# A change to a kernel

A Trainium2 kernel in Tile for eight cores. Each change is traced through the code before it is run; then its result is given, and at the end why.

## The inputs

From the reference program:

~~~python
kernel_name = 'mk_conv_seq_d2_conv_nhwc192_b73fcd'
~~~

The reference program's inputs, by name, type and shape, before any split over the cores:

~~~text
x: bfloat16 [16, 56, 56, 192]
L0_conv_ln1_w: bfloat16 [192]
L0_conv_ln1_b: bfloat16 [192]
L0_conv_qkv_w: bfloat16 [192, 576]
L0_conv_qkv_b: bfloat16 [576]
L0_conv_proj_w: bfloat16 [192, 192]
L0_conv_proj_b: bfloat16 [192]
L0_conv_ln2_w: bfloat16 [192]
L0_conv_ln2_b: bfloat16 [192]
L0_conv_mlp_w1: bfloat16 [192, 768]
L0_conv_mlp_b1: bfloat16 [768]
L0_conv_mlp_w2: bfloat16 [768, 192]
L0_conv_mlp_b2: bfloat16 [192]
L1_conv_x_proj_weight: bfloat16 [4, 44, 192]
L1_conv_dt_projs_weight: bfloat16 [4, 192, 12]
L1_conv_dt_projs_bias: bfloat16 [4, 192]
L1_conv_A_logs: bfloat16 [768, 16]
L1_conv_Ds: bfloat16 [768]
L1_conv_ln_weight: bfloat16 [192]
L1_conv_ln_bias: bfloat16 [192]
~~~

## The kernel

This version passes the check below.

~~~python
import math
from contextlib import ExitStack
import concourse.bass as bass
from concourse import mybir
from concourse.masks import make_identity
F32 = mybir.dt.float32
I32 = mybir.dt.int32
I16 = mybir.dt.int16
BF = mybir.dt.bfloat16
AF = mybir.ActivationFunctionType
OP = mybir.AluOpType
AX = mybir.AxisListType
ET = mybir.EngineType
C = 192
L = 3136
CH = 784
NS = 16
G = 2
LO, HI = slice(0, 64), slice(64, 128)
ALL = slice(0, 128)
def input_shard_spec():
    return {"x": (("core_a", "core_b", "hbm"), None, None, None)}
def kernel(tc, ins, outs):
    Kern(tc, tc.nc, ins, outs[0]).build()
class Kern:
    def __init__(self, tc, nc, ins, out):
        self.tc, self.nc, self.ins, self.out = tc, nc, ins, out
        self.upfront = True
        self.rot = 0
        self.rows_done = 0
    def mm(self, out, lhsT, rhs, start=True, stop=True, **kw):
        self.nc.tensor.matmul(out, lhsT=lhsT, rhs=rhs, start=start, stop=stop, **kw)
    def bank(self, dt=F32):
        return self.psm.tile([128, 512 if dt == F32 else 1024], dt, tag="m", name="pm")
    def acopy(self, out, in_, scale=1.0, bias=None):
        if bias is None:
            self.nc.scalar.activation(out, in_, AF.Copy, scale=scale)
        else:
            self.nc.scalar.activation(out, in_, AF.Identity, scale=scale, bias=bias)
    def ecopy(self, out, in_, bias=None):
        if not self.upfront:
            self.acopy(out, in_, bias=bias)
        elif bias is None:
            self.nc.vector.tensor_copy(out, in_)
        else:
            self.nc.vector.tensor_scalar(out, in_, bias, None, OP.add)
    def build(self):
        tc, nc = self.tc, self.nc
        with ExitStack() as es:
            ec = es.enter_context
            self.cst = ec(tc.tile_pool(name="cst", bufs=1))
            self.dram = ec(tc.tile_pool(name="dram", bufs=1, space=bass.MemoryType.DRAM))
            ec(tc.manual_schedule(engines={ET.PE, ET.Activation, ET.DVE, ET.Pool}))
            self.sp = ec(tc.tile_pool(name="prep", bufs=1))
            self.idf = self.cst.tile([128, 128], F32, name="idf")
            make_identity(nc, self.idf[:])
            psum = tc.tile_pool(name="psum", bufs=8, space=bass.MemoryType.PSUM)
            self.psm = psum.__enter__()
            self.open_l0(4)
            self.setup_first()
            self.plan()
            g0 = self.preps[0]
            rows = [(img, wi) for img in range(2) for wi in (7, 0, 1, 2, 3, 4, 5, 6)]
            gens, self.rest = [self.l0(*r) for r in rows[:-4]], rows[-4:]
            self.interleave(gens, 4, [self.setup_layer0(), self.setup_scan(), self.wait_for_rows(g0)], apart=6)
            for _ in g0:
                pass
            self.ready = 1
            self.close_l0()
            psum.__exit__(None, None, None)
            self.upfront = False
            self.psm = ec(tc.tile_pool(name="psm", bufs=2, space=bass.MemoryType.PSUM))
            self.psb = ec(tc.tile_pool(name="psb", bufs=1, space=bass.MemoryType.PSUM))
            self.ss = ec(tc.tile_pool(name="scan", bufs=1, reuse_waits="tile"))
            for i in range(2):
                self.yN.append(self.ss.tile([128, L], BF, name="yN0") if i == 0 else self.xT[0])
                self.yX.append(self.ss.tile([128, L], BF, name="yX0") if i == 0 else self.xU[0])
            self.yU.append(self.ss.tile([128, L], BF, name="yU0"))
            self.scan_phase(ec)
    def interleave(self, gens, width, extra=(), apart=0):
        gens, extra = list(gens), list(extra)
        live, since = [], apart
        while gens or live or extra:
            if extra and next(extra[0], "end") == "end":
                extra.pop(0)
            since += 1
            while gens and len(live) < width and since >= apart:
                live.append(gens.pop(0))
                since = 0
            live = [g for g in live if next(g, "end") != "end"]
    def wait_for_rows(self, gen):
        while self.rows_done < 3:
            yield
        yield from gen
    def setup_first(self):
        nc, ins, cst = self.nc, self.ins, self.cst
        self.loads = {}
        for wi in (7, 0, 1, 2, 3)[:4]:
            self.load(0, wi)
        w = self.w = lambda n: ins[n][:]
        names = ["ln1w", "ln1b", "ln2w", "ln2b", "projb", "b2"]
        full = ["L0_conv_ln1_w", "L0_conv_ln1_b", "L0_conv_ln2_w", "L0_conv_ln2_b", "L0_conv_proj_b", "L0_conv_mlp_b2"]
        vr = self.lp.tile([18, 192], BF, name="vr")
        for i, n in enumerate(full):
            nc.scalar.dma_start(out=vr[i:i + 1, :], in_=w(n).unsqueeze(0))
        nc.scalar.dma_start(out=vr[6:9, :], in_=w("L0_conv_qkv_b").rearrange("(a c) -> a c", a=3))
        nc.scalar.dma_start(out=vr[9:13, :], in_=w("L1_conv_Ds").rearrange("(a c) -> a c", a=4))
        nc.scalar.dma_start(out=vr[13:17, :], in_=w("L1_conv_dt_projs_bias"))
        nc.scalar.dma_start(out=vr[17:18, :], in_=w("L1_conv_ln_weight").unsqueeze(0))
        names += ["qb", "kb", "vb"] + ["D%d" % k for k in range(4)] + ["dtb%d" % k for k in range(4)] + ["lnw"]
        self.vr = vr
        b1r = self.lp.tile([6, 128], BF, name="b1r")
        nc.scalar.dma_start(out=b1r[:], in_=w("L0_conv_mlp_b1").rearrange("(a c) -> a c", a=6))
        self.b1r = b1r
        vb = cst.tile([128, 2, 18], BF, name="vb")
        vf = cst.tile([128, 2, 18], F32, name="vf")
        b1f = cst.tile([128, 6], F32, name="b1f")
        self.vbt, self.vft, self.b1f = vb, vf, b1f
        col = lambda n: (0 if n[-1] == "L" else 1, names.index(n[:-1]))
        self.vb = lambda n, sl=ALL: vb[sl, col(n)[0], col(n)[1]:col(n)[1] + 1]
        self.vf = lambda n, sl=ALL: vf[sl, col(n)[0], col(n)[1]:col(n)[1] + 1]
        q = w("L0_conv_qkv_w")
        self.qkvl = cst.tile([128, 576], BF, name="qkvl")
        self.qkvu = cst.tile([128, 576], BF, name="qkvu")
        nc.vector.memset(self.qkvu[HI, :], 0.0)
        for t, r, e in ((self.qkvl, slice(0, 128), nc.sync), (self.qkvu[LO, :], slice(128, 192), nc.scalar)):
            e.dma_start(out=t[:, 0:192], in_=q[r, 0:192])
            e.dma_start(out=t[:, 192:256], in_=q[r, 320:384])
            e.dma_start(out=t[:, 256:384], in_=q[r, 192:320])
            e.dma_start(out=t[:, 384:576], in_=q[r, 384:576])
        p = w("L0_conv_proj_w")
        self.prl = cst.tile([128, 256], BF, name="prl")
        self.pru = cst.tile([128, 256], BF, name="pru")
        nc.vector.memset(self.pru[HI, :], 0.0)
        for t, r in ((self.prl, slice(0, 128)), (self.pru[LO, :], slice(128, 192))):
            nc.sync.dma_start(out=t[:, 0:192], in_=p[r, :])
            nc.sync.dma_start(out=t[:, 192:256], in_=p[r, 128:192])
        w1 = w("L0_conv_mlp_w1")
        self.w1l = cst.tile([128, 768], BF, name="w1l")
        self.w1u = cst.tile([128, 768], BF, name="w1u")
        nc.vector.memset(self.w1u[HI, :], 0.0)
        nc.sync.dma_start(out=self.w1l[:], in_=w1[0:128, :])
        nc.scalar.dma_start(out=self.w1u[LO, :], in_=w1[128:192, :])
        w2 = w("L0_conv_mlp_w2").rearrange("(a p) c -> p a c", p=128)
        self.w2 = cst.tile([128, 6, 256], BF, name="w2")
        nc.sync.dma_start(out=self.w2[:, :, 0:192], in_=w2)
        nc.scalar.dma_start(out=self.w2[:, :, 192:256], in_=w2[:, :, 128:192])
        self.xw = self.lp.tile([44, 4, 192], BF, name="xw")
        nc.sync.dma_start(out=self.xw[:], in_=w("L1_conv_x_proj_weight").rearrange("k c d -> c k d"))
        self.dwl = self.lp.tile([128, 4, 12], BF, name="dwl")
        self.dwu = self.lp.tile([64, 4, 12], BF, name="dwu")
        dw = w("L1_conv_dt_projs_weight")
        nc.sync.dma_start(out=self.dwl[:], in_=dw[:, 0:128, :].rearrange("k d r -> d k r"))
        nc.sync.dma_start(out=self.dwu[:], in_=dw[:, 128:192, :].rearrange("k d r -> d k r"))
        self.alg = self.lp.tile([128, 6, 16], BF, name="alg")
        al = w("L1_conv_A_logs").rearrange("(k d) n -> d k n", k=4)
        nc.sync.dma_start(out=self.alg[:, 0:4], in_=al[0:128])
        for j in range(2):
            for e, sl in enumerate((LO, HI)):
                nc.sync.dma_start(out=self.alg[sl, 4 + j], in_=al[128:192, 2 * j + e])
        self.lnbrow = cst.tile([128, 192], BF, name="lnbrow")
        nc.gpsimd.memset(self.lnbrow[:], 0.0)
        nc.sync.dma_start(out=self.lnbrow[0:1, :], in_=w("L1_conv_ln_bias").unsqueeze(0))
        idf = self.idf
        ident = self.ident = cst.tile([128, 128], BF, name="ident")
        nc.vector.tensor_copy(ident[:], idf[:])
        self.mhalf = cst.tile([98, 4], F32, name="mhalf")
        nc.vector.memset(self.mhalf[:], -0.5)
        self.id56 = cst.tile([128, 56], BF, name="id56")
        nc.vector.tensor_copy(self.id56[LO, :], ident[LO, 0:56])
        nc.vector.tensor_copy(self.id56[HI, :], ident[HI, 64:120])
        self.ones = cst.tile([128, 128], BF, name="ones")
        nc.vector.memset(self.ones[:], 1.0)
        cl = self.cl = cst.tile([128, 256], BF, name="cl")
        cu = cst.tile([128, 256], BF, name="cu")
        nc.vector.memset(cl[:], -1.0)
        nc.vector.memset(cu[:], -1.0)
        nc.vector.tensor_scalar(cl[:, 0:128], idf[:], 192.0, -1.0, OP.mult, OP.add)
        for c0 in (128, 192):
            nc.vector.tensor_scalar(cu[LO, c0:c0 + 64], idf[LO, 0:64], 192.0, -1.0, OP.mult, OP.add)
            nc.vector.tensor_scalar(cu[HI, c0:c0 + 64], idf[HI, 64:128], 192.0, -1.0, OP.mult, OP.add)
        self.cun = cst.tile([128, 256], BF, name="cun")
        self.cux = cst.tile([128, 256], BF, name="cux")
        for t, sl, z in ((self.cun, LO, HI), (self.cux, HI, LO)):
            nc.vector.tensor_copy(t[sl, :], cu[sl, :])
            nc.vector.memset(t[z, :], 0.0)
        self.onesu = cst.tile([128, 1], BF, name="onesu")
        nc.vector.memset(self.onesu[LO, :], 1.0)
        nc.vector.memset(self.onesu[HI, :], 0.0)
        self.row1 = cst.tile([128, 98], BF, name="row1")
        nc.vector.memset(self.row1[:], 0.0)
        nc.vector.memset(self.row1[0:1, :], 1.0)
        self.bias = cst.tile([128, 12], F32, name="bias")
        self.xT = [cst.tile([128, L], BF, name="xT%d" % i) for i in range(2)]
        self.xU = [cst.tile([128, L], BF, name="xU%d" % i) for i in range(2)]
        self.yN, self.yX, self.yU = [], [], []
        self.u = [self.sp.tile([128, 7, 2, 64], BF, name="u%d" % i) for i in range(3)]
        self.upar = 0
        self.dc = [self.sp.tile([128, 7, 2, 64], BF, name="dc%d" % i) for i in range(2)]
        self.uT = [self.sp.tile([128, 7, 2, 128], BF, name="uT%d" % i) for i in range(4)]
        self.utpar = 0
        self.uTbusy = [False] * 4
        self.A = cst.tile([128, 6, 16], F32, name="A")
        self.dtb = cst.tile([128, 6], F32, name="dtb")
        self.wdcl = cst.tile([128, 4, 128], BF, name="wdcl")
        self.wdcu = cst.tile([128, 4, 128], BF, name="wdcu")
        self.wdt = cst.tile([128, 4, 256], BF, name="wdt")
        self.diagD = cst.tile([128, 2, 128], BF, name="diagD")
        self.diagW = cst.tile([128, 2, 128], BF, name="diagW")
        self.carry = [cst.tile([128, NS], F32, name="carry%d" % t) for t in range(3)]
    def setup_layer0(self):
        nc = self.nc
        ident, qkvl, qkvu, bias = self.ident, self.qkvl, self.qkvu, self.bias
        p = self.bank(BF)
        nc.tensor.transpose(p[:, 0:18], self.vr[:, 0:128], ident[0:18, 0:18])
        nc.tensor.transpose(p[LO, 18:36], self.vr[:, 128:192], ident[0:18, 0:18])
        nc.tensor.transpose(p[HI, 18:36], self.vr[:, 128:192], ident[0:18, 0:18])
        nc.tensor.transpose(p[:, 36:42], self.b1r[:, :], ident[0:6, 0:6])
        nc.vector.tensor_copy(self.vbt[:].rearrange("p a b -> p (a b)"), p[:, 0:36])
        nc.vector.tensor_copy(self.vft[:].rearrange("p a b -> p (a b)"), p[:, 0:36])
        nc.vector.tensor_copy(self.b1f[:], p[:, 36:42])
        yield
        scale = (C // 6) ** -0.5
        pt = self.bank()
        j = [0]
        def fold(wl, wu, c0, m, vl, vu):
            o = pt[0:m, j[0]:j[0] + 1]
            j[0] += 1
            self.mm(o, wl[:, c0:c0 + m], vl, True, False)
            self.mm(o, wu[:, c0:c0 + m], vu, False, True)
            return o
        bl, bu = self.vb("ln1bL"), self.vb("ln1bU")
        bbf = self.cst.tile([128, 2], BF, name="bbf")
        nc.vector.memset(bbf[HI, 1:2], 0.0)
        o = [fold(qkvl, qkvu, c0, m, bl, bu) for c0, m in ((0, 128), (128, 128), (256, 128), (384, 128), (512, 64))]
        nc.vector.tensor_scalar(bias[:, 0:1], o[0], self.vf("qbL"), scale, OP.add, OP.mult)
        nc.vector.tensor_scalar(bias[LO, 1:2], o[1][LO], self.vf("qbU", LO), scale, OP.add, OP.mult)
        nc.vector.tensor_scalar(bias[HI, 1:2], o[1][HI], self.vf("kbU", HI), None, OP.add)
        nc.vector.tensor_scalar(bias[:, 2:3], o[2], self.vf("kbL"), None, OP.add)
        nc.vector.tensor_scalar(bbf[:, 0:1], o[3], self.vf("vbL"), None, OP.add)
        nc.vector.tensor_scalar(bbf[LO, 1:2], o[4], self.vf("vbU", LO), None, OP.add)
        for d, n, sl in ((qkvl, "ln1wL", ALL), (qkvu, "ln1wU", ALL)):
            nc.vector.tensor_scalar(d[:, 0:192], d[:, 0:192], self.vf(n, sl), scale, OP.mult, OP.mult)
            nc.vector.tensor_scalar(d[:, 192:576], d[:, 192:576], self.vf(n, sl), None, OP.mult)
        yield
        o = [fold(self.prl, self.pru, c0, 128, bbf[:, 0:1], bbf[:, 1:2]) for c0 in (0, 128)]
        nc.vector.tensor_scalar(bias[:, 4:5], o[0], self.vf("projbL"), None, OP.add)
        nc.vector.tensor_scalar(bias[:, 5:6], o[1], self.vf("projbU"), None, OP.add)
        bl, bu = self.vb("ln2bL"), self.vb("ln2bU")
        j0 = j[0]
        for i in range(6):
            fold(self.w1l, self.w1u, i * 128, 128, bl, bu)
        nc.vector.tensor_tensor(bias[:, 6:12], pt[:, j0:j0 + 6], self.b1f[:], OP.add)
        nc.vector.tensor_scalar(self.w1l[:], self.w1l[:], self.vf("ln2wL"), None, OP.mult)
        nc.vector.tensor_scalar(self.w1u[:], self.w1u[:], self.vf("ln2wU"), None, OP.mult)
        yield
    def setup_scan(self):
        nc, ident, idf = self.nc, self.ident, self.idf
        for t in (self.wdcl, self.wdcu, self.wdt, *self.u, *self.dc, *self.uT):
            nc.gpsimd.memset(t[:], 0.0)
        for k in range(4):
            p = self.bank(BF)
            nc.tensor.transpose(p[:, 0:44], self.xw[:, k, 0:128], ident[0:44, 0:44])
            nc.tensor.transpose(p[LO, 64:108], self.xw[:, k, 128:192], ident[0:44, 0:44])
            nc.tensor.transpose(p[HI, 64:108], self.xw[:, k, 128:192], ident[0:44, 0:44])
            nc.tensor.transpose(p[0:12, 128:256], self.dwl[:, k, :], ident[:, :])
            nc.tensor.transpose(p[0:12, 256:320], self.dwu[:, k, :], ident[LO, LO])
            yield
            us = LO if k % 2 == 0 else HI
            for o, ps, wdc in ((0, ALL, self.wdcl), (64, us, self.wdcu)):
                nc.vector.tensor_copy(wdc[ps, k, 0:12], p[ps, o:o + 12])
                nc.vector.tensor_copy(wdc[ps, k, 32:48], p[ps, o + 28:o + 44])
                nc.vector.tensor_copy(wdc[ps, k, 64:80], p[ps, o + 12:o + 28])
            nc.vector.tensor_copy(self.wdt[0:12, k, 0:128], p[0:12, 128:256])
            o = 128 if k % 2 == 0 else 192
            nc.vector.tensor_copy(self.wdt[0:12, k, o:o + 64], p[0:12, 256:320])
            yield
        nc.scalar.activation(self.A[:], self.alg[:], AF.Exp)
        nc.vector.tensor_scalar(self.A[:], self.A[:], -1.0, None, OP.mult)
        nc.vector.tensor_copy(self.dtb[:, 0:4], self.vft[:, 0, 13:17])
        for j in range(2):
            nc.vector.tensor_copy(self.dtb[LO, 4 + j:5 + j], self.vf("dtb%dU" % (2 * j), LO))
            nc.vector.tensor_copy(self.dtb[HI, 4 + j:5 + j], self.vf("dtb%dU" % (2 * j + 1), HI))
        dsum = self.cst.tile([128, 2], F32, name="dsum")
        nc.vector.tensor_reduce(dsum[:], self.vft[:, :, 9:13], axis=AX.X, op=OP.add)
        nc.vector.memset(self.diagD[:, 1], 0.0)
        nc.vector.tensor_scalar(self.diagD[:, 0], idf[:], dsum[:, 0:1], None, OP.mult)
        nc.vector.tensor_scalar(self.diagD[LO, 1], idf[LO, :], dsum[LO, 1:2], None, OP.mult)
        nc.vector.memset(self.diagW[:, 1], 0.0)
        nc.vector.tensor_scalar(self.diagW[:, 0], idf[:], self.vf("lnwL"), None, OP.mult)
        nc.vector.tensor_scalar(self.diagW[LO, 1], idf[LO, :], self.vf("lnwU", LO), None, OP.mult)
        yield
    def open_l0(self, n):
        self._l0 = self.tc.tile_pool(name="l0_%d" % n, bufs=1, **({} if n > 1 else {"reuse_waits": "tile"}))
        self.lp = lp = self._l0.__enter__()
        self.lb = n
        self.l0par = 0
        self.qwl = [lp.tile([128, 8, 64], BF, name="qwl%d" % i) for i in range(n)]
        self.qku = [lp.tile([128, 8, 64], BF, name="qku%d" % i) for i in range(n)]
        self.kel = [lp.tile([128, 4, 8, 49], BF, name="kel%d" % i) for i in range(n)]
        self.keu = [lp.tile([128, 2, 8, 49], BF, name="keu%d" % i) for i in range(n)]
        self.oeu = [lp.tile([128, 7, 59], BF, name="oeu%d" % i) for i in range(n)]
        for i in range(n):
            for t in (self.qwl[i], self.qku[i], self.kel[i], self.keu[i], self.oeu[i]):
                self.nc.gpsimd.memset(t[:], 0.0)
    def close_l0(self):
        self._l0.__exit__(None, None, None)
    def load(self, img, wi):
        nc = self.nc
        x = self.ins["x"]
        h0 = (7 * wi + 3) % 56
        xt = self.lp.tile([98, 4, 256], BF, tag="xt", name="xt", bufs=2 if self.lb == 1 else self.lb)
        for d, f in ((slice(0, 192), slice(0, 192)), (slice(192, 256), slice(128, 192))):
            if wi < 7:
                src = x[img, h0:h0 + 7].rearrange("h w c -> (h w) c").rearrange("(q p) c -> p q c", p=98)
                nc.sync.dma_start(out=xt[:, :, d], in_=src[:, :, f])
            else:
                sa = x[img, 52:56].rearrange("h w c -> (h w) c")[:, f]
                sb = x[img, 0:3].rearrange("h w c -> (h w) c")[:, f]
                nc.sync.dma_start(out=xt[:, 0:2, d], in_=sa[0:196].rearrange("(q p) c -> p q c", p=98))
                nc.sync.dma_start(out=xt[0:28, 2, d], in_=sa[196:224])
                nc.sync.dma_start(out=xt[28:98, 2, d], in_=sb[0:70])
                nc.sync.dma_start(out=xt[:, 3, d], in_=sb[70:168])
        self.loads[(img, wi)] = xt
    def rstd(self, var, scale, eps, n4=4):
        nc, lp = self.nc, self.lp
        v = lp.tile([98, 4], F32, tag="lv", name="lv", bufs=self.lb)
        rt = lp.tile([98, 4], F32, tag="lr", name="lr", bufs=self.lb)
        nc.scalar.activation(v[:], var, AF.Copy, scale=scale, bias=eps)
        yield
        nc.gpsimd.tensor_tensor(rt[:], v[:], self.mhalf[:], OP.pow)
        yield
        return rt
    def ln(self, terms, outl, outu, rdt=BF):
        nc, lp = self.nc, self.lp
        xcl = lp.tile([128, 392], BF, tag="xnl", name="xcl", bufs=self.lb)
        xcu = lp.tile([128, 392], BF, tag="xnu", name="xcu", bufs=self.lb)
        sl = lp.tile([128, 392], BF, tag="sql", name="sql", bufs=self.lb)
        su = lp.tile([128, 392], BF, tag="squ", name="squ", bufs=self.lb)
        for xc, s, cs in ((xcl, sl, slice(0, 128)), (xcu, su, slice(128, 256))):
            p = self.bank()
            for i, (kind, ap) in enumerate(terms):
                wt = {"l": self.cl, "n": self.cun, "x": self.cux}[kind]
                self.mm(p[:, 0:392], wt[:, cs], ap, i == 0, i == len(terms) - 1)
            yield
            self.acopy(xc[:], p[:, 0:392], scale=1.0 / 192.0)
            nc.scalar.activation(s[:], p[:, 0:392], AF.Square, scale=1.0 / 192.0)
        yield
        p = self.bank()
        for q in range(4):
            qs = slice(98 * q, 98 * q + 98)
            self.mm(p[0:98, q:q + 1], sl[:, qs], self.ones[:, 0:1], True, False)
            self.mm(p[0:98, q:q + 1], su[:, qs], self.onesu[:, :], False, True)
        yield
        rt = yield from self.rstd(p[0:98, 0:4], 1.0 / 192.0, 1e-5)
        p = self.bank()
        for q in range(4):
            self.mm(p[:, 98 * q:98 * q + 98], rt[:, q:q + 1].broadcast_to([98, 128]), self.idf[0:98, 0:98])
        yield
        r = lp.tile([128, 392], rdt, tag="rr", name="rr", bufs=self.lb)
        self.acopy(r[:], p[:, 0:392])
        yield
        e = nc.gpsimd if rdt == BF else nc.vector
        e.tensor_mul(outl, xcl[:], r[:])
        e.tensor_mul(outu, xcu[:], r[:])
        yield
    def l0(self, img, wi, nxt=None):
        nc, lp = self.nc, self.lp
        B1, B2 = self.lb, 2 * self.lb
        h0 = (7 * wi + 3) % 56
        if (img, wi) not in self.loads:
            self.load(img, wi)
            yield
        xt = self.loads.pop((img, wi))
        st = lp.tile([98, 4, 6], F32, tag="st", name="st", bufs=B1)
        mv = lp.tile([98, 4, 2], F32, tag="mv", name="mv", bufs=B1)
        for q in range(4):
            nc.vector.bn_stats(st[:, q], xt[:, q, 0:192])
        for q in range(4):
            nc.vector.bn_aggr(mv[:, q], st[:, q])
        p = self.bank(BF)
        for q in range(4):
            nc.tensor.transpose(p[:, q * 98:(q + 1) * 98], xt[:, q, 0:128], self.ident[0:98, 0:98])
        for q in range(4):
            nc.tensor.transpose(p[:, 392 + q * 98:392 + (q + 1) * 98], xt[:, q, 128:256], self.ident[0:98, 0:98])
        yield
        xl = lp.tile([128, 392], BF, tag="xl", name="xl", bufs=B1)
        xu = lp.tile([128, 392], BF, tag="xu", name="xu", bufs=B1)
        self.ecopy(xl[:], p[:, 0:392])
        self.ecopy(xu[:], p[:, 392:784])
        rt = yield from self.rstd(mv[:, :, 1], 1.0, 1e-5)
        xn = xt
        for q in range(4):
            nc.vector.tensor_scalar(xn[:, q], xt[:, q], mv[:, q, 0:1], rt[:, q:q + 1], OP.subtract, OP.mult)
        yield
        p = self.bank(BF)
        for q in range(4):
            nc.tensor.transpose(p[:, q * 98:(q + 1) * 98], xn[:, q, 0:128], self.ident[0:98, 0:98])
        for q in range(4):
            nc.tensor.transpose(p[:, 392 + q * 98:392 + (q + 1) * 98], xn[:, q, 128:256], self.ident[0:98, 0:98])
        yield
        xnl = lp.tile([128, 8, 49], BF, tag="xnl", name="xnl", bufs=B1)
        xnu = lp.tile([128, 8, 49], BF, tag="xnu", name="xnu", bufs=B1)
        for dst, o in ((xnl, 0), (xnu, 392)):
            a3 = p[:, o:o + 392].rearrange("p (r w) -> p r w", w=56)
            d4 = dst[:].rearrange("p j (r c) -> p r j c", c=7)
            self.ecopy(d4[:, :, 0:7], a3[:, :, 3:52].rearrange("p r (j c) -> p r j c", c=7))
            self.ecopy(d4[:, :, 7, 0:4], a3[:, :, 52:56])
            self.ecopy(d4[:, :, 7, 4:7], a3[:, :, 0:3])
        yield
        if nxt is not None:
            self.load(*nxt)
        par = self.l0par % self.lb
        self.l0par += 1
        qwl, qku, kel, keu, oeu = self.qwl[par], self.qku[par], self.kel[par], self.keu[par], self.oeu[par]
        fl = xnl[:].rearrange("p j q -> p (j q)")
        fu = xnu[:].rearrange("p j q -> p (j q)")
        kl = lp.tile([128, 8, 49], BF, tag="sql", name="kl", bufs=B1)
        def proj(c0):
            p = self.bank()
            self.mm(p[:, 0:392], self.qkvl[:, c0:c0 + 128], fl, True, False)
            self.mm(p[:, 0:392], self.qkvu[:, c0:c0 + 128], fu, False, True)
            return p[:, 0:392].rearrange("p (j q) -> p j q", q=49)
        a = proj(128)
        yield
        self.acopy(qku[:, :, 0:49], a, bias=self.bias[:, 1:2])
        a = proj(256)
        yield
        for h in range(2):
            nc.sync.dma_start(out=keu[32 * h:32 * h + 32, h], in_=qku[64 + 32 * h:96 + 32 * h, :, 0:49])
        self.acopy(kl[:], a, bias=self.bias[:, 2:3])
        a = proj(0)
        yield
        for h in range(4):
            nc.sync.dma_start(out=kel[32 * h:32 * h + 32, h], in_=kl[32 * h:32 * h + 32])
        self.acopy(qwl[:, :, 0:49], a, bias=self.bias[:, 0:1])
        oel = lp.tile([128, 7, 59], BF, tag="oel", name="oel", bufs=B1)
        H = lp.tile([128, 2892], BF, tag="H", name="H", bufs=B1)
        vs = [H[0:49, 384 * i:384 * i + 384] for i in range(2)]
        prs = [H[:, 768 + 294 * i:768 + 294 * i + 294].rearrange("p (h k) -> p h k", h=6) for i in range(2)]
        pTs = [H[0:49, 1356 + 768 * i:1356 + 768 * i + 768] for i in range(2)]
        def mm_v(j):
            p = self.bank()
            for e in range(2):
                o = p[0:49, e * 192:(e + 1) * 192]
                self.mm(o, xnl[:, j + e, :], self.qkvl[:, 384:576], True, False)
                self.mm(o, xnu[:, j + e, :], self.qkvu[:, 384:576], False, True)
            return p
        def ev_v(p, i):
            self.acopy(vs[i], p[0:49, 0:384])
            return vs[i].rearrange("p (e c) -> p e c", e=2)
        def mm_s(j):
            p = self.bank()
            for e in range(2):
                sl = slice(64 * e, 64 * e + 64)
                self.mm(p[sl, 0:196], qwl[:, j + e, :], kel[:, :, j + e, :])
                self.mm(p[sl, 196:294], qku[:, j + e, :], keu[:, :, j + e, :])
            return p
        def ev_max(p):
            nm = lp.tile([128, 6], F32, tag="nm", name="nm", bufs=B2)
            nc.vector.tensor_reduce(nm[:], p[:, 0:294].rearrange("p (h k) -> p h k", h=6), axis=AX.X, op=OP.max, negate=True)
            return nm
        def ev_exp(p, nm, i):
            s3 = p[:, 0:294].rearrange("p (h k) -> p h k", h=6)
            pr = prs[i]
            for h in range(6):
                nc.scalar.activation(pr[:, h], s3[:, h], AF.Exp, bias=nm[:, h:h + 1])
            return pr
        def norm(pr):
            es = lp.tile([128, 6], F32, tag="es", name="es", bufs=B2)
            nc.vector.tensor_reduce(es[:], pr, axis=AX.X, op=OP.add)
            nc.vector.reciprocal(es[:], es[:])
            nc.gpsimd.tensor_mul(pr, pr, es[:].unsqueeze(2).broadcast_to([128, 6, 49]))
        def mm_t(pr):
            p = self.bank(BF)
            for h in range(6):
                nc.tensor.transpose(p[0:49, h * 128:(h + 1) * 128], pr[:, h], self.ident[:, :])
            return p
        def ev_t(p, i):
            self.ecopy(pTs[i], p[0:49, 0:768])
            return pTs[i].rearrange("p (h q) -> p h q", h=6)
        def mm_o(p, i, v, pT):
            for h in range(6):
                sl = slice(32 * (h % 4), 32 * (h % 4) + 32)
                for e in range(2):
                    c0 = 256 * (h // 4) + 128 * i + 64 * e
                    self.mm(p[sl, c0:c0 + 49], v[:, e, 32 * h:32 * h + 32], pT[:, h, 64 * e:64 * e + 49])
        for j in (0, 4):
            p = mm_v(j)
            yield
            va = ev_v(p, 0)
            p = mm_s(j)
            yield
            nm = ev_max(p)
            yield
            pa = ev_exp(p, nm, 0)
            p = mm_v(j + 2)
            yield
            vb_ = ev_v(p, 1)
            norm(pa)
            p = mm_s(j + 2)
            yield
            nm = ev_max(p)
            yield
            pb = ev_exp(p, nm, 1)
            p = mm_t(pa)
            yield
            ta = ev_t(p, 0)
            norm(pb)
            yield
            p = mm_t(pb)
            yield
            tb = ev_t(p, 1)
            yield
            p = self.bank()
            mm_o(p, 0, va, ta)
            mm_o(p, 1, vb_, tb)
            yield
            c0 = 7 * j + 3
            for dst, sl, o in ((oel, ALL, 0), (oeu, LO, 256)):
                src = p[sl, o:o + 256].rearrange("p (a q) -> p a q", a=4)[:, :, 0:49].rearrange("p a (r c) -> p a r c", c=7)
                self.ecopy(dst[sl, :, c0:c0 + 28].rearrange("p r (a c) -> p a r c", c=7), src)
        yield
        nc.gpsimd.tensor_copy(oel[:, :, 0:3], oel[:, :, 56:59])
        nc.gpsimd.tensor_copy(oeu[:, :, 0:3], oeu[:, :, 56:59])
        yield
        x1l = lp.tile([128, 392], BF, tag="x1l", name="x1l", bufs=B1)
        x1u = lp.tile([128, 392], BF, tag="x1u", name="x1u", bufs=B1)
        for x1, x0, c0, b in ((x1l, xl, 0, 4), (x1u, xu, 128, 5)):
            p = self.bank()
            self.mm(p[:, 0:392], self.ident[:, :], x0[:], True, False)
            self.mm(p[:, 0:392], self.prl[:, c0:c0 + 128], oel[:, :, 0:56], False, False)
            self.mm(p[:, 0:392], self.pru[:, c0:c0 + 128], oeu[:, :, 0:56], False, True)
            yield
            self.ecopy(x1[:], p[:, 0:392], bias=self.bias[:, b:b + 1])
        yield
        x2l = lp.tile([128, 392], BF, tag="sql", name="x2l", bufs=B1)
        x2u = lp.tile([128, 392], BF, tag="squ", name="x2u", bufs=B1)
        yield from self.ln([("l", x1l[:]), ("n", x1u[:])], x2l[:], x2u[:])
        hf = H[:, 0:2352]
        h1 = hf.rearrange("p (a b) -> p a b", a=6)
        for i in range(6):
            p = self.bank()
            self.mm(p[:, 0:392], self.w1l[:, i * 128:(i + 1) * 128], x2l[:], True, False)
            self.mm(p[:, 0:392], self.w1u[:, i * 128:(i + 1) * 128], x2u[:], False, True)
            if i % 2 == 1:
                yield
            self.acopy(h1[:, i], p[:, 0:392], bias=self.bias[:, 6 + i:7 + i])
        yield
        nc.scalar.activation(hf, hf, AF.Gelu)
        yield "heavy"
        pieces = [(0, 7, h0)] if wi < 7 else [(0, 4, 52), (4, 7, 0)]
        for c0, x1 in ((0, x1l), (128, x1u)):
            p = self.bank()
            self.mm(p[:, 0:392], self.ident[:, :], x1[:], True, False)
            for i in range(6):
                self.mm(p[:, 0:392], self.w2[:, i, c0:c0 + 128], h1[:, i], False, i == 5)
            yield
            for a, b, d in pieces:
                s = p[:, 56 * a:56 * b]
                if c0 == 0:
                    self.ecopy(self.xT[img][:, 56 * d:56 * (d + b - a)], s, bias=self.vf("b2L"))
                else:
                    self.ecopy(self.xU[img][LO, 56 * d:56 * (d + b - a)], s[LO], bias=self.vf("b2U", LO))
                    self.ecopy(self.xU[img][HI, 0:L].rearrange("p (w h) -> p h w", h=56)[:, d:d + b - a],
                               s[HI].rearrange("p (r w) -> p r w", w=56), bias=self.vf("b2U", HI))
        self.rows_done += 1
        yield
    def tview(self, buf, k, c, r0, nr):
        if k % 2 == 0:
            o = (14 * c + r0) * 56
            return buf[:, o:o + nr * 56].rearrange("p (r w) -> p r w", w=56)
        v = buf[:, 0:L].rearrange("p (h w) -> p w h", w=56)
        return v[:, 14 * c + r0:14 * c + r0 + nr, :]
    def plan(self):
        self.groups, self.blocks, self.preps = [], [], []
        def add(img, c, tiles):
            gi = len(self.groups)
            self.groups.append((img, c, tiles))
            self.preps.append(self.prep(gi))
            for t in tiles:
                self.blocks.append((gi, t))
        add(0, 0, [("T", 0)])
        add(0, 0, [("U", 0, 1), ("T", 1)])
        for c in range(1, 4):
            add(0, c, [("T", 0), ("U", 0, 1), ("T", 1)])
        for c in (3, 2, 1, 0):
            add(0, c, [("T", 3), ("U", 2, 3), ("T", 2)])
        for c in range(4):
            add(1, c, [("T", 0), ("U", 0, 1), ("T", 1)])
        for c in (3, 2):
            add(1, c, [("T", 3), ("U", 2, 3), ("T", 2)])
        for c in (1, 0):
            add(1, c, [("T", 3), ("U", 2, 3)])
        for c in (1, 0):
            add(1, c, [("T", 2)])
        self.res = [dict() for _ in self.groups]
    def prep(self, gi):
        nc, sp = self.nc, self.sp
        img, c, tiles = self.groups[gi]
        res = self.res[gi]
        XT, XU = self.xT[img], self.xU[img]
        ks = []
        for t in tiles:
            for k in t[1:]:
                if k not in ks:
                    ks.append(k)
        for k in ks:
            dc = self.dc[k % 2]
            for hf in range(2):
                p = self.bank()
                o = p[:, 0:392]
                self.mm(o, self.wdcl[:, k], self.tview(XT, k, c, 7 * hf, 7), True, False)
                o0 = c * CH + 392 * hf
                us = LO if gi == 0 else ALL
                self.mm(o, self.wdcu[us, k], XU[us, o0:o0 + 392], False, True)
                yield
                self.acopy(dc[:, :, hf, 0:56], o.rearrange("p (s w) -> p s w", w=56))
            cd = self.dram.tile([NS, CH], BF, tag="cd%d" % (k % 2), name="cd", bufs=3)
            for hf in range(2):
                nc.sync.dma_start(out=cd[:, 392 * hf:392 * hf + 392].rearrange("n (s w) -> n s w", w=56), in_=dc[32:48, :, hf, 0:56])
            yield
            bt = sp.tile([128, 7, NS], F32, tag="bt%d" % (k % 2), name="bt", bufs=3)
            p = self.bank()
            for s in range(7):
                self.mm(p[:, s * NS:(s + 1) * NS], dc[:, s].rearrange("p e w -> p (e w)"), self.ident[:, 64:80])
            yield
            self.acopy(bt[:].rearrange("p s n -> p (s n)"), p[:, 0:7 * NS])
            res[k] = (dc, cd, bt)
        dts = []
        for t in tiles:
            dt = sp.tile([128, CH], F32, tag="dt", name="dt", bufs=5)
            dts.append(dt)
            ti = t[1] if t[0] == "T" else 4 + t[1] // 2
            for hf in range(2):
                p = self.bank()
                sl = slice(392 * hf, 392 * hf + 392)
                if t[0] == "T":
                    self.mm(p[:, 0:392], self.wdt[:, t[1], 0:128], res[t[1]][0][:, :, hf, 0:56])
                else:
                    for e, k in enumerate(t[1:]):
                        self.mm(p[:, 0:392], self.wdt[:, k, 128:256], res[k][0][:, :, hf, 0:56], e == 0, e == 1)
                yield
                self.acopy(dt[:, sl], p[:, 0:392], bias=self.dtb[:, ti:ti + 1])
        for dt in dts:
            nc.scalar.activation(dt[:], dt[:], AF.Softplus)
        yield "heavy"
        us_ = []
        for t, dt in zip(tiles, dts):
            u = self.u[self.upar % 3]
            self.upar += 1
            us_.append(u)
            o = u[:].rearrange("p s e w -> p e s w")[:, :, :, 0:56]
            xv = self.tview(XT, t[1], c, 0, 14) if t[0] == "T" else self.tview(XU, 0, c, 0, 14)
            nc.gpsimd.tensor_tensor(o, dt[:].rearrange("p (e s w) -> p e s w", e=2, s=7),
                                    xv.rearrange("p (e s) w -> p e s w", e=2), OP.mult)
            yield
        yield
        yield
        for t, dt, u in zip(tiles, dts, us_):
            slot = self.utpar % 4
            self.utpar += 1
            while self.uTbusy[slot]:
                yield "wait"
            self.uTbusy[slot] = True
            p = self.bank(BF)
            for s in range(7):
                nc.tensor.transpose(p[:, s * 128:(s + 1) * 128], u[:, s].rearrange("p e w -> p (e w)"), self.ident[:, :])
            yield
            uT = self.uT[slot]
            for e, ps in enumerate((LO, HI)):
                self.acopy(uT[ps, :, e, :], p[ps, 0:896].rearrange("p (s d) -> p s d", s=7))
            res[t] = (dt, uT, slot)
        yield
    def make_diag(self, bt, n, idx):
        nc = self.nc
        d = self.ss.tile([128, 7, 56], BF, tag="dg", name="dg", bufs=26)
        if idx % 4 != 3:
            nc.gpsimd.tensor_tensor(d[:], self.id56[:].unsqueeze(1).broadcast_to([128, 7, 56]),
                                    bt[:, :, n:n + 1].broadcast_to([128, 7, 56]), OP.mult)
        else:
            for s in range(7):
                nc.scalar.activation(d[:, s], self.id56[:], AF.Copy, scale=bt[:, s, n:n + 1])
        return d
    def scan_phase(self, ec):
        nc, sp, tc = self.nc, self.ss, self.tc
        blocks, groups = self.blocks, self.groups
        nb = len(blocks)
        its = [(bi, n) for bi in range(nb) for n in range(NS)]
        T = len(its)
        atile, btile, htile, gtile, ytile, cbc, dgt = {}, {}, {}, {}, {}, {}, {}
        didx = [0]
        done, queued = set(), []
        LC, LD, LE, LB = 6, 6, 4, 2
        self.fq, self.sends = [], []
        state = {"cool": 0}
        self.open_l0(1)
        rest = self.rest
        self.load(*rest[0])
        l0q = [self.l0(*r, rest[i + 1] if i + 1 < len(rest) else None) for i, r in enumerate(rest)]
        due = [i for i, (bi, n) in enumerate(its) if groups[blocks[bi][0]][0] == 1][0] - 56
        state.update(credit=0.0, units=len(rest) * 52)
        def l0_unit():
            v = next(l0q[0], "end")
            state["units"] -= 1
            if v != "end":
                return v
            l0q.pop(0)
            if not l0q:
                self.close_l0()
                self.lp = ec(tc.tile_pool(name="fin", bufs=1, reuse_waits="tile"))
                self.lb = 2
                self.yN[1:], self.yX[1:] = [self.xT[0]], [self.xU[0]]
                self.yU.append(self.lp.tile([128, L], BF, name="yU1"))
        def final_unit():
            while self.fq:
                v = next(self.fq[0], "end")
                if v != "end":
                    return v
                self.fq.pop(0)
            return None
        def prep_to(gi):
            while self.ready <= min(gi, len(groups) - 1):
                while groups[self.ready][0] == 1 and l0q:
                    l0_unit()
                for v in self.preps[self.ready]:
                    assert v != "wait", "blocks in preparation exceed the buffers"
                self.ready += 1
        def prep_unit(gi):
            if self.ready >= len(groups) or self.ready > gi + (2 if len(groups[self.ready][2]) == 1 else 1):
                return None
            if groups[self.ready][0] == 1 and l0q:
                return None
            v = next(self.preps[self.ready], "end")
            if v == "end":
                self.ready += 1
                return None
            return v
        def info(i):
            bi, n = its[i]
            gi, t = blocks[bi]
            img, c, _ = groups[gi]
            return bi, n, gi, t, img, c, self.res[gi]
        def stage_c(i):
            bi, n, gi, t, img, c, res = info(i)
            cb = sp.tile([128, G, CH], BF, tag="cb", name="cb", bufs=4)
            for k, us in ((t[1], ALL),) if t[0] == "T" else zip(t[1:], (LO, HI)):
                m = us.stop - us.start
                nc.sync.dma_start(out=cb[us], in_=res[k][1][n:n + G].unsqueeze(0).broadcast_to([m, G, CH]))
            cbc[i // G] = cb
        def stage_d(i):
            bi, n, gi, t, img, c, res = info(i)
            for k in t[1:]:
                if (gi, k, n) not in dgt:
                    dgt[(gi, k, n)] = self.make_diag(res[k][2], n, didx[0])
                    didx[0] += 1
        def stage_e(i):
            bi, n, gi, t, img, c, res = info(i)
            a = sp.tile([128, CH], F32, tag="a", name="a", bufs=5)
            ti = t[1] if t[0] == "T" else 4 + t[1] // 2
            nc.scalar.activation(a[:], res[t][0][:], AF.Exp, scale=self.A[:, ti, n:n + 1])
            atile[i] = a
        def stage_b(i):
            bi, n, gi, t, img, c, res = info(i)
            uT = res[t][1]
            b = self.psb.tile([128, 1024], F32, tag="b", name="b", bufs=2)
            for s in range(7):
                for e in range(2):
                    c0 = 120 + 392 * e + 56 * s
                    if t[0] == "T":
                        self.mm(b[:, c0:c0 + 56], uT[:, s, e, :], dgt[(gi, t[1], n)][:, s])
                    else:
                        for k, us in zip(t[1:], (LO, HI)):
                            self.mm(b[us, c0:c0 + 56], uT[:, s, e, us], dgt[(gi, k, n)][:, s])
            btile[i] = b
            if n == NS - 1:
                self.uTbusy[res[t][2]] = False
        def cidx(t):
            return 2 if t[0] == "U" else t[1] % 2
        def stage_s(i):
            bi, n, gi, t, img, c, res = info(i)
            if n % G == 0:
                htile[i // G] = sp.tile([128, G, CH], BF, tag="h", name="h", bufs=4)
            h = htile[i // G]
            a, b = atile.pop(i), btile.pop(i)
            rev = t[1] >= 2
            first = c == (3 if rev else 0)
            sl = slice(None, None, -1) if rev else slice(None)
            init = 0.0 if first else self.carry[cidx(t)][:, n:n + 1]
            nc.vector.tensor_tensor_scan(h[:, n % G, :][:, sl], a[:, :][:, sl], b[:, 120:904][:, sl], init, OP.mult, OP.add)
        def stage_g(i):
            bi, n, gi, t, img, c, res = info(i)
            q = i // G
            h = htile.pop(q)
            rev = t[1] >= 2
            if c != (0 if rev else 3):
                e = 0 if rev else CH - 1
                nc.scalar.activation(self.carry[cidx(t)][:, n + 1 - G:n + 1].unsqueeze(2), h[:, :, e:e + 1], AF.Copy)
            g = sp.tile([128, G, CH], BF, tag="g", name="g", bufs=4)
            eng = nc.vector if q % 4 == 3 else nc.gpsimd
            eng.tensor_mul(g[:].rearrange("p g l -> p (g l)"), h[:].rearrange("p g l -> p (g l)"), cbc.pop(q)[:].rearrange("p g l -> p (g l)"))
            gtile[q] = g
        def stage_y(i):
            bi, n, gi, t, img, c, res = info(i)
            acc = self.yU[img] if t[0] == "U" else (self.yN, self.yX)[t[1] % 2][img]
            cs = slice(c * CH, (c + 1) * CH)
            if n == 0:
                y = ytile[bi] = self.psb.tile([128, 1024], F32, tag="y", name="y", bufs=1)
                w = None
                if t[1] == 0:
                    w, src = (self.diagD[:, 0], self.xT[img]) if t[0] == "T" else (self.diagD[:, 1], self.xU[img])
                elif t[1] >= 2:
                    w, src = self.ident[:, :], acc
                if w is not None:
                    self.mm(y[:, 64:512], w, src[:, c * CH:c * CH + 448], True, False)
                    self.mm(y[:, 512:848], w, src[:, c * CH + 448:c * CH + 784], True, False)
            y = ytile[bi]
            g = gtile[i // G]
            start = n == 0 and t == ("T", 1)
            stop = n == NS - 1
            self.mm(y[:, 64:512], self.ident[:, :], g[:, n % G, 0:448], start, stop)
            self.mm(y[:, 512:848], self.ident[:, :], g[:, n % G, 448:784], start, stop)
            if n == NS - 1:
                self.acopy(acc[:, cs], ytile.pop(bi)[:, 64:848])
                done.add((img, c, t))
                if img == 1 and t[-1] in (2, 3):
                    for cc in (3, 2, 1, 0):
                        if cc not in queued and (1, cc, ("T", 2)) in done and (1, 0, ("T", 3)) in done and (1, 0, ("U", 2, 3)) in done:
                            queued.append(cc)
                            self.fq += [self.final(1, cc, hf) for hf in range(2)]
                if t == ("T", 2):
                    if img == 0 and c == 0:
                        self.fq += [self.final(img, cc, hf) for cc in range(4) for hf in range(2)]
        if True:
            prep_to(0)
            LY = 7
            for i in range(-LC, T + LY + 1):
                j = i + LC
                if j < T and j % G == 0:
                    prep_to(blocks[its[j][0]][0])
                    stage_c(j)
                j = i + LD
                if 0 <= j < T:
                    stage_d(j)
                if 0 <= i < T:
                    stage_s(i)
                j = i + LB
                if 0 <= j < T:
                    stage_b(j)
                if 0 <= i < T:
                    gi = blocks[its[i][0]][0]
                    if state["cool"] > 0:
                        state["cool"] -= 1
                    else:
                        v = [prep_unit(gi)]
                        if len(groups[gi][2]) < 2:
                            v.append(prep_unit(gi))
                        if l0q:
                            state["credit"] += max(0.3, state["units"] / max(1, due - i))
                            while l0q and state["credit"] >= 1.0:
                                v.append(l0_unit())
                                state["credit"] -= 1.0
                        else:
                            v.append(final_unit())
                            if len(self.fq) > 2:
                                v.append(final_unit())
                            self.send_unit()
                        if "heavy" in v:
                            state["cool"] = 2
                j = i - 1
                if 0 <= j < T and j % G == G - 1:
                    stage_g(j)
                j = i - LY
                if 0 <= j < T:
                    stage_y(j)
                j = i + LE
                if 0 <= j < T:
                    stage_e(j)
            self.upfront = True
            live = []
            while self.fq or live or self.sends:
                while self.fq and len(live) < 2:
                    live.append(self.fq.pop(0))
                live = [g for g in live if next(g, "end") != "end"]
                self.send_unit()
    def final(self, img, c, hf):
        nc, tc, lp = self.nc, self.tc, self.lp
        o = c * CH + hf * 392
        r0 = 14 * c + 7 * hf
        tr = lambda buf, ps: buf[ps, 0:L].rearrange("p (w h) -> p h w", h=56)[:, r0:r0 + 7, :]
        yN, yX, yU = self.yN[img], self.yX[img], self.yU[img]
        fl = lp.tile([128, 392], BF, tag="sql", name="fl", bufs=2)
        fu = lp.tile([128, 392], BF, tag="squ", name="fu", bufs=2)
        yield from self.ln([("l", yN[:, o:o + 392]), ("l", tr(yX, ALL)),
                            ("n", yU[:, o:o + 392]), ("x", tr(yU, ALL))], fl[:], fu[:], F32)
        dst = self.out.rearrange("(r i) h w c -> i r (h w) c", i=2)[img, :, o:o + 392]
        dst = dst.rearrange("r (p q) c -> p r (q c)", q=4)
        for q in range(0, 4, 2):
            while len(self.sends) > 4:
                yield
            ot = lp.tile([98, 2, 192], BF, tag="ot", name="ot", bufs=6)
            p = self.bank()
            for e in range(2):
                pp = p[0:98, e * 192:(e + 1) * 192]
                a = fl[:, :].rearrange("p (t q) -> p q t", q=4)[:, q + e]
                b = fu[:, :].rearrange("p (t q) -> p q t", q=4)[:, q + e]
                self.mm(pp, self.row1[:, :], self.lnbrow[:, :], True, False)
                self.mm(pp[:, 0:128], a, self.diagW[:, 0], False, False)
                self.mm(pp[:, 128:192], b, self.diagW[:, 1, 0:64], False, True)
            yield
            self.acopy(ot[:].rearrange("p q c -> p (q c)"), p[0:98, 0:384])
            self.sends.append(self.gather(ot, dst[:, :, q * 192:(q + 2) * 192]))
        yield
    def send_unit(self):
        if self.sends and next(self.sends[0], "end") == "end":
            self.sends.pop(0)
    def gather(self, ot, dst):
        nc, tc, lp = self.nc, self.tc, self.lp
        every = lp.tile([98, 8, 384], BF, tag="every", name="every", bufs=2)
        with tc.collective(replica_groups=[list(range(8))], shared_outs=[every[:]], sems=1) as cc:
            (recv,) = cc.sems
            cc.remote_dma_broadcast_einops(every[:], ot[:].rearrange("p q c -> p (q c)"), remote_sem=recv, repeat="R p f -> S p R f")
            for _ in range(2):
                yield
            cc.wait_inc(recv, 16, acquire=[every[:]])
        nc.sync.dma_start(out=dst, in_=every[:])
        yield
~~~

## The check

Each version is built for the chip and then run in the instruction-level simulator with its race detector on. The run must end, and the outputs must be finite and agree with the reference within bounds. A version can fail by a data race, a semaphore race, a deadlock, NaN or inf, wrong values, a read of memory that it has not written, or a refusal by the build. The simulator fills memory that was never written with NaN and refuses most reads of bytes that still belong to an earlier tile. Tile gives a tile its slot at its first write; tiles of one tag take their slots in the order in which the code first writes them, while other ready work may be reordered; a deadlock over slots is found when the kernel is built. The race detector takes semaphore waits and drains, with what follows from them, as order. Queue order serves between TensorE's matmuls and transposes, except in the row-tile case below; on another engine it does not order a compute instruction's write after an earlier compute instruction's read, whatever the distance. It also counts as data races, when nothing orders them, two engines on one PSUM bank and 32-partition quadrant, reads included; two matmuls from different row tiles of one tiling mode into one bank and quadrant; and two Pool instructions in which different Q7 cores both read or both write the same 16 partitions, the cores being counted from each operand's start partition. A wait on an engine's compute instruction covers its earlier compute instructions. Most reads of SBUF or PSUM bytes last written under another tensor's name are refused, padding included.

## Change 1, to the kernel above

~~~diff
--- before.py
+++ after.py
@@ -353,6 +353,10 @@
             self.mm(p[0:98, q:q + 1], su[:, qs], self.onesu[:, :], False, True)
         yield
         rt = yield from self.rstd(p[0:98, 0:4], 1.0 / 192.0, 1e-5)
+        if rdt == F32:
+            yield
+            yield
+            yield
         p = self.bank()
         for q in range(4):
             self.mm(p[:, 98 * q:98 * q + 98], rt[:, q:q + 1].broadcast_to([98, 128]), self.idf[0:98, 0:98])
@@ -360,6 +364,8 @@
         r = lp.tile([128, 392], rdt, tag="rr", name="rr", bufs=self.lb)
         self.acopy(r[:], p[:, 0:392])
         yield
+        if rdt == F32:
+            yield
         e = nc.gpsimd if rdt == BF else nc.vector
         e.tensor_mul(outl, xcl[:], r[:])
         e.tensor_mul(outu, xcu[:], r[:])
@@ -862,8 +868,6 @@
                                 state["credit"] -= 1.0
                         else:
                             v.append(final_unit())
-                            if len(self.fq) > 2:
-                                v.append(final_unit())
                             self.send_unit()
                         if "heavy" in v:
                             state["cool"] = 2
@@ -916,7 +920,7 @@
             self.sends.pop(0)
     def gather(self, ot, dst):
         nc, tc, lp = self.nc, self.tc, self.lp
-        every = lp.tile([98, 8, 384], BF, tag="every", name="every", bufs=2)
+        every = lp.tile([98, 8, 384], BF, tag="every", name="every", bufs=3)
         with tc.collective(replica_groups=[list(range(8))], shared_outs=[every[:]], sems=1) as cc:
             (recv,) = cc.sems
             cc.remote_dma_broadcast_einops(every[:], ot[:].rearrange("p q c -> p (q c)"), remote_sem=recv, repeat="R p f -> S p R f")
~~~

### Trace

1. The diff, hunk by hunk.
   - `ln`, after `rstd`: three extra `yield`s when `rdt == F32`. Only `final` passes F32. `rt` (tag "lr") lives longer.
   - `ln`, before the multiplies: one extra `yield` for F32. `r` (tag "rr") lives longer, as do `xcl` and `xcu`.
   - `scan_phase`: the second `final_unit()` per trip is removed.
   - `gather`: tag "every" goes from 2 to 3 slots of [98, 8, 384] BF in pool "fin".

2. Do the three yields hold a PSUM bank? The stats bank `p[0:98, 0:4]` is read by `nc.scalar.activation(v[:], var, ...)`, the first line of `rstd`, before its first yield. The next `self.bank()` comes after the new yields. No bank is held across them. Tag "m" has 2 slots; one prep and one final, or two finals in the tail, hold one bank each.

3. Can the longer lives of `rt`, `r`, `xcl`, `xcu` exceed their slots? `self.lb = 2` is set when "fin" opens. The scan loop advances only `self.fq[0]`; the tail keeps `len(live) < 2`. Two generators, one tile each per tag, two slots: enough.

4. Tag "sql" carries both `sl` and `fl`. `sl` is last read by the stats matmuls, before `rstd`; `fl` is first written at `e.tensor_mul(outl, ...)`. A generator thus needs one slot at a time, and two generators need two. "squ" is alike.

5. Could slower finals read bytes that image 1 has overwritten? `final(0, ...)` reads `yN[0]`, `yX[0]`, `yU[0]`. Image 1 accumulates into `xT[0]`, `xU[0]` and yU1, which are other tensors. Leftovers drain in `while self.fq or live or self.sends`, so nothing is lost.

6. Sends: `while len(self.sends) > 4: yield` lets two generators pass at 4 and reach 6; "ot" has `bufs=6`. Only `self.sends[0]` advances, so gathers keep program order on every core. How the collective takes its semaphore is not printed; the count 16 is unchanged.

7. Does the third "every" slot fit? One slot is 8 × 384 × 2 = 6144 B per partition. The total is added up in bytes, small tiles rounded to 32.
   - cst: constants up to `b1f` 800; qkv 2304; proj 1024; w1 3072; w2 3072; lnbrow 384; ident 256; mhalf 32; id56 128; ones 256; cl, cu, cun, cux 2048; onesu, row1, bias 320; xT and xU 4 × 6272 = 25088; A and dtb 416; wdcl, wdcu, wdt 4096; diagD, diagW 1024; carry 192; bbf, dsum 64. Sum 44576.
   - prep: u 5376; dc 3584; uT 14336; bt 6 × 448 = 2688; dt 5 × 3136 = 15680. Sum 41664.
   - scan: yN0, yX0, yU0 18816; dg 26 × 784 = 20384; cb 12544; a 15680; h 12544; g 12544. Sum 92512.
   - These three stay open: 178752.

8. Pool "fin" on top: yU1 6272; sql, squ, xnl, xnu 8 × 784 = 6272; lv, lr 128; rr 2 × 1568 = 3136; ot 6 × 768 = 4608; every 3 × 6144 = 18432. Sum 38848. With two slots it was 32704.

9. Does `close_l0()` free anything that helps? l0_1 is closed before "fin" opens, so it is not in the sum; "fin" takes that space and, at 38848, is larger than l0_1 at about 25.7 KB. `self._l0` with n = 4 closed long before. Nothing else leaves while "fin" is open.

10. Totals: 178752 + 32704 = 211456 before, 178752 + 38848 = 217600 after. The Trainium skill's SBUF page gives 224 KiB active less 16 KiB of DMA descriptor scratch, about 208 KiB = 212992 B. The old total fits with 1536 B left; the new one is over by 4608 B. Rounding of small tiles accounts for only some hundreds of bytes and cannot close that.

11. Weighing: the yields and the slower rate trace clean in slots, banks and aliasing. The extra slot exceeds SBUF, and that is met when pool "fin" is placed, before any simulation. The remaining doubt is the exact usable limit, which the page states as approximate. The forecast is a refusal by the build for lack of space.

Verdict before the run: the build refuses it (chance of passing: 17 in 100).

### Result

The version was refused by the build.

~~~text
ValueError: Not enough space for pool "fin" with 38.0625 kb per partition, max_allocated=0 in MemoryType.SB. There was 32.875 kb per partition left
Pool allocated at kernel.py:795
~~~

## Trying a fix

Steps 7 to 10 found it: with three "every" slots, pool "fin" needs 38.0625 kb against 32.875 kb left, 5312 B too many. A repair that keeps the third slot must free that much elsewhere; tags "a" and "h" each hold a spare 3136 B slot, so the third slot can stay.

~~~diff
--- before.py
+++ after.py
@@ -763,5 +763,5 @@
         def stage_e(i):
             bi, n, gi, t, img, c, res = info(i)
-            a = sp.tile([128, CH], F32, tag="a", name="a", bufs=5)
+            a = sp.tile([128, CH], F32, tag="a", name="a", bufs=4)
             ti = t[1] if t[0] == "T" else 4 + t[1] // 2
             nc.scalar.activation(a[:], res[t][0][:], AF.Exp, scale=self.A[:, ti, n:n + 1])
@@ -787,5 +787,5 @@
             bi, n, gi, t, img, c, res = info(i)
             if n % G == 0:
-                htile[i // G] = sp.tile([128, G, CH], BF, tag="h", name="h", bufs=4)
+                htile[i // G] = sp.tile([128, G, CH], BF, tag="h", name="h", bufs=3)
             h = htile[i // G]
             a, b = atile.pop(i), btile.pop(i)
~~~

The patch frees 6272 B, leaving 39.0 kb for 38.0625 kb. `stage_s(i)` reads its "a" tile before `stage_e(i + 4)` writes one, so four suffice. `stage_g` takes h tile q once tile q + 1 has begun, so three suffice. Every new slot wait points to earlier code. The remaining risk is a fault of the slower finals or the third "every" slot that the refusal hid; it looks small. Chance of passing: 86 in 100.

The patched version passed the check.

The run confirms that the two freed slots make room for "fin", and that no race or wrong value appears in the simulator with the third "every" slot, the yields and the slower finals; the patched version was not run on a chip. It cures the fault for the check and keeps the whole change. It gives up slack in "a" and "h". Tag "every" itself was another place, at the price of its third slot.

## Why change 1 failed

The deciding rule is in the message: a pool must fit in what is left of its memory. Tile sizes come from the code, and the Trainium skill's SBUF page gives about 208 KiB usable, which agrees. Before the change, two "every" slots made "fin" 32832 B and left 832 B. `self.close_l0()` runs before "fin" opens, so l0_1's space was already counted as free.

On a chip. The build refuses this version, so no program exists and nothing reaches a chip.

The trace in hindsight. The forecast was right, and steps 7 to 10 decided it by the right cause. Step 8, "8 × 784 = 6272": these slots take 800 B each, 6400 B, so "Sum 38848" is 38976 and 32704 is 32832. Step 7, "dg 26 × 784 = 20384": 26 × 800 = 20800, so that pool is 92928 B and the three open pools 179168 B, not 178752. Step 10, "1536 B left" and "over by 4608 B": by the message 832 B and 5312 B. Its totals 211456 and 217600 recount to 212000 and 218144. The message settles the doubt over the usable limit: 33664 B were left for "fin", 160 B less than the recount gives; no printed line explains these. The patched version bears out in the simulator the yields and the slower rate of steps 2 to 6, and runs with three "every" slots.

To carry over. When a change adds a slot or enlarges a tile in a nearly full SBUF, add up in bytes, with each slot padded to 32 bytes, the pools that are open together; their sum must fit in the usable space, also where a pool opens late.
